# Placement of the first pair's early operand splits inside the second block's feature-tile loop

A Trainium2 kernel in Tile, reviewed for correctness before it was run.

## The reference

~~~python
import numpy as np
import jax
import jax.numpy as jnp
def _softmax(x, axis=-1):
    return jax.nn.softmax(x, axis=axis)
def _gelu(x):
    return jax.nn.gelu(x, approximate=True)
def _silu(x):
    return jax.nn.silu(x)
def _sigmoid(x):
    return jax.nn.sigmoid(x)
def _layernorm(x, axis=-1, eps=1e-05):
    m = jnp.mean(x, axis=axis, keepdims=True)
    v = jnp.var(x, axis=axis, keepdims=True)
    return (x - m) / jnp.sqrt(v + eps)
def _scatter_add(tgt, idx, src, axis=0):
    return tgt.at[idx].add(src)
def _segment_sum(src, seg, n):
    return jax.ops.segment_sum(src, seg, n)
kernel_name = 'mk_prb_d1_jaxref_r2_013e1a'
def setup_inputs(seed: int=0):
    np.random.seed(seed)
    _w = jnp.asarray
    def _L0_attn_setup():
        import jax, jax.numpy as jnp
        import numpy as np
        H = 2048
        D = H // 4
        key = jax.random.key(seed)
        k1, k2, k3, k4, k5 = jax.random.split(key, 5)
        x = jax.random.normal(k1, (4, 2048, H), dtype=jnp.float32)
        s_in = 1.0 / np.sqrt(H)
        Wqkv = jax.random.normal(k2, (H, 3 * D), dtype=jnp.float32) * s_in
        bqkv = jax.random.normal(k3, (3 * D,), dtype=jnp.float32) * 0.01
        Wo = jax.random.normal(k4, (D, H), dtype=jnp.float32) * (1.0 / np.sqrt(D))
        bo = jax.random.normal(k5, (H,), dtype=jnp.float32) * 0.01
        return {'x': x, 'Wqkv': Wqkv, 'bqkv': bqkv, 'Wo': Wo, 'bo': bo}
    _L0_attn_in = _L0_attn_setup()
    def _L0_ffn_setup():
        import jax, jax.numpy as jnp
        import numpy as np
        IN_F = 2048
        OUT_F = 2048
        RANK = 8
        NUM_EXPERTS = 64
        TOP_K = 16
        ROUTER_DIM = 16
        ALPHA = 32
        SCALING = ALPHA / TOP_K
        BOTTLENECK = NUM_EXPERTS * RANK
        key = jax.random.key(seed)
        ks = jax.random.split(key, 5)
        x = jax.random.normal(ks[0], (4, 2048, IN_F), dtype=jnp.float32)
        bound_a = float(np.sqrt(6.0 / IN_F))
        A_w = jax.random.uniform(ks[1], (BOTTLENECK, IN_F), jnp.float32, -bound_a, bound_a)
        B_w = jax.random.normal(ks[2], (OUT_F, BOTTLENECK), dtype=jnp.float32) * 0.02
        Wq_w = jax.random.normal(ks[3], (ROUTER_DIM, IN_F), dtype=jnp.float32) * 0.02
        keys = jax.random.normal(ks[4], (NUM_EXPERTS, ROUTER_DIM), dtype=jnp.float32) * 0.01
        return {'x': x, 'A_w': A_w, 'B_w': B_w, 'Wq_w': Wq_w, 'keys': keys}
    _L0_ffn_in = _L0_ffn_setup()
    _d = {'L0_attn_x': _L0_attn_in['x'], 'L0_attn_Wqkv': _L0_attn_in['Wqkv'], 'L0_attn_bqkv': _L0_attn_in['bqkv'], 'L0_attn_Wo': _L0_attn_in['Wo'], 'L0_attn_bo': _L0_attn_in['bo'], 'L0_ffn_A_w': _L0_ffn_in['A_w'], 'L0_ffn_B_w': _L0_ffn_in['B_w'], 'L0_ffn_Wq_w': _L0_ffn_in['Wq_w'], 'L0_ffn_keys': _L0_ffn_in['keys']}
    _x0 = _d['L0_attn_x']
    _d['L0_attn_x'] = jax.random.normal(jax.random.fold_in(jax.random.key(seed), 1), (2, 2048, 2048), dtype=_x0.dtype)
    del _x0
    return _d
def reference(L0_attn_x, L0_attn_Wqkv, L0_attn_bqkv, L0_attn_Wo, L0_attn_bo, L0_ffn_A_w, L0_ffn_B_w, L0_ffn_Wq_w, L0_ffn_keys):
    def _L0_attn_ref(x, Wqkv, bqkv, Wo, bo):
        import jax, jax.numpy as jnp
        import numpy as np
        H = 2048
        D = H // 4
        B, S, C = x.shape
        d = C // 4
        qkv = jnp.einsum('bsc,cf->bsf', x, Wqkv) + bqkv
        qkv = qkv.reshape(B, S, 3, d)
        q, k, v = (qkv[:, :, 0], qkv[:, :, 1], qkv[:, :, 2])
        scale = 1.0 / jnp.sqrt(jnp.float32(d)).astype(x.dtype)
        attn = jnp.einsum('bqd,bkd->bqk', q, k) * scale
        attn = jax.nn.softmax(attn, axis=-1)
        out = jnp.einsum('bqk,bkd->bqd', attn, v)
        return jnp.einsum('bqd,dc->bqc', out, Wo) + bo
    def _L0_ffn_ref(x, A_w, B_w, Wq_w, keys):
        import jax, jax.numpy as jnp
        import numpy as np
        IN_F = 2048
        OUT_F = 2048
        RANK = 8
        NUM_EXPERTS = 64
        TOP_K = 16
        ROUTER_DIM = 16
        ALPHA = 32
        SCALING = ALPHA / TOP_K
        BOTTLENECK = NUM_EXPERTS * RANK
        q = jnp.einsum('bsd,rd->bsr', x, Wq_w)
        scores = jnp.einsum('bsr,er->bse', q, keys)
        top_vals, top_idx = jax.lax.top_k(scores, TOP_K)
        top_w = jax.nn.softmax(top_vals, axis=-1)
        gate = jnp.sum(jax.nn.one_hot(top_idx, NUM_EXPERTS, dtype=top_w.dtype) * top_w[..., None], axis=-2)
        z = jnp.einsum('bsd,nd->bsn', x, A_w)
        z = z.reshape(*z.shape[:-1], NUM_EXPERTS, RANK)
        z_gated = (z * gate[..., None]).reshape(*z.shape[:-2], BOTTLENECK)
        out = jnp.einsum('bsn,on->bso', z_gated, B_w) * SCALING
        return out
    x = L0_attn_x
    xn = _layernorm(x, axis=-1)
    x = x + _L0_attn_ref(xn, L0_attn_Wqkv, L0_attn_bqkv, L0_attn_Wo, L0_attn_bo) + _L0_ffn_ref(xn, L0_ffn_A_w, L0_ffn_B_w, L0_ffn_Wq_w, L0_ffn_keys)
    return x
_drawn_inputs = setup_inputs
def setup_inputs(seed=0):
    import zlib
    import numpy as np
    out = dict(_drawn_inputs(seed))
    spreads = {}
    factors = {'L0_attn_bqkv': 5.802, 'L0_attn_bo': 5.737}
    for name, (base, spread) in spreads.items():
        noise = np.random.default_rng([zlib.crc32(name.encode()), seed]).standard_normal(out[name].shape)
        drawn = base * np.exp(spread * noise) if base else spread * noise
        out[name] = jnp.asarray(drawn.astype(out[name].dtype))
    for name, factor in factors.items():
        out[name] = (out[name] * factor).astype(out[name].dtype)
    return out
~~~

## The kernel before

This version deadlocked:

~~~text
DeadlockException: Deadlock detected!
Tile qr_5508 (needed by I-5509, InstMemset from kernel.py::221) is waiting for a slot of tag 'qr' (without tag= or offset=, a tile's tag is its name) of pool 'const' (bufs=1); all of that tag's slots are held by qr_4296.
Tile wu_3720 (needed by I-3721, InstDMACopy from kernel.py::437) is waiting for a slot of tag 'B36' of pool 'sb' (bufs=1); all of that tag's slots are held by t_3716.
Tile pw_3832 (needed by I-3833, InstDMACopy from kernel.py::501) is waiting for a slot of tag 'G7' of pool 'sb' (bufs=1); all of that tag's slots are held by wh_3769.
Tile xq_3881 (needed by I-3882, InstDMACopy from kernel.py::514) is waiting for a slot of tag 'B20' of pool 'sb' (bufs=1); all of that tag's slots are held by xh_2049.
Tile xq_3883 (needed by I-3884, InstDMACopy from kernel.py::514) is waiting for a slot of tag 'B21' of pool 'sb' (bufs=1); all of that tag's slots are held by xh_2056.
Tile xq_3885 (needed by I-3886, InstDMACopy from kernel.py::514) is waiting for a slot of tag 'B0' of pool 'sb' (bufs=1); all of that tag's slots are held by xh_2063.
Tile xq_3887 (needed by I-3888, InstDMACopy from kernel.py::514) is waiting for a slot of tag 'B1' of pool 'sb' (bufs=1); all of that tag's slots are held by xh_2070.
Tile pw_3999 (needed by I-4000, InstDMACopy from kernel.py::501) is waiting for a slot of tag 'G8' of pool 'sb' (bufs=1); all of that tag's slots are held by pw_3874.
[cut]
~~~

Parts that the change does not touch are left out, as marked.

~~~python
from contextlib import ExitStack
import concourse.bass as bass
import concourse.tile as tile
from concourse import mybir
from concourse.masks import make_identity
from concourse._compat import with_exitstack
F32 = mybir.dt.float32
FR = mybir.dt.float32r
AF = mybir.ActivationFunctionType
ALU = mybir.AluOpType
AX = mybir.AxisListType
PSUM = bass.MemoryType.PSUM
DRAM = bass.MemoryType.DRAM
P = 128
C = 2048
NCH = C // P
D = 512
ND = D // P
NE = 64
RANK = 8
RD = 16
TOPK = 16
T = 512
NT = T // P
VH = (D + RD) // 2
EPS = 1e-5
SCALE = 1.0 / (512.0 ** 0.5)
LOW = -3.0e38
LAG = 20
def raw(ap):
    return ap.bitcast(F32)
class Ring:
    def __init__(self, pool, *tags):
        self.pool, self.tags, self.n = pool, tags, 0
    def __call__(self, shape, dtype, name):
# ... lines 36 to 40 left out
        whole = self.pool.tile([shape[0], n], dtype, name=name, tag=t, bufs=1)
# ... lines 42 to 47 left out
PASSES = ((1, 0), (0, 1), (0, 0))
@with_exitstack
def attn_ffn_kernel(ctx: ExitStack, tc, x, xT, wq, wv, wob, bqk, bv, bo, keysT, out):
    nc = tc.nc
    NTOK = x.shape[0]
    SEQ = 2048
    NB = NTOK // T
    BPB = SEQ // T
    NK = SEQ // P
    KC = 2 * ND
    HC = NCH // 2
    NFP = 6
    dram = ctx.enter_context(tc.tile_pool(name="scratch", bufs=1, space=DRAM))
    const = ctx.enter_context(tc.tile_pool(name="const", bufs=1))
    sb = ctx.enter_context(tc.tile_pool(name="sb", bufs=1))
    psum = ctx.enter_context(tc.tile_pool(name="psum", bufs=1, space=PSUM))
# ... lines 64 to 73 left out
    for tag, words in order:
        sb.tile([P, words], F32, name=f"slot{tag}", tag=tag, bufs=1)
    def acc():
        return psum.tile([P, T], F32, name="acc", tag="acc", bufs=7)
    def misc(shape=None):
        return psum.tile(shape or [P, T], F32, name="misc", tag="misc", bufs=1)
    ident = const.tile([P, P], F32, name="ident")
    make_identity(nc, ident)
    nhalf = const.tile([P, NT], F32, name="nhalf")
# ... lines 83 to 93 left out
    def product(ps, st, mv, first, end):
        for n, (a_, b_) in enumerate(PASSES):
            last["pe"] = nc.tensor.matmul(
                ps, st(a_), mv(b_), start=first and n == 0, stop=end and n == 2
            )
    def scratch(name, n):
        return [dram.tile([P, 2, T], F32, name=f"{name}{j}") for j in range(n)]
# ... lines 101 to 103 left out
    oz_d = [dram.tile([2, ND, P, T], F32, name=f"oz_d{i}") for i in range(NB)]
    sq_d = [[dram.tile([P, HC * P], F32, name=f"sq_d{k}_{fp}") for fp in range(NFP)] for k in range(4)]
    sv_d = [[dram.tile([P, HC // 2, VH], F32, name=f"sv_d{k}_{g}") for g in range(2)] for k in range(4)]
    tw_d = [[dram.tile([P, 2, 2, T], F32, name=f"tw_d{p}_{kk}") for kk in range(ND)] for p in range(2)]
# ... lines 108 to 129 left out
    bv_sb = const.tile([P, ND], F32, name="bv_sb")
    kblk = const.tile([P, NT, NE], F32, name="kblk")
    bqk_sb = const.tile([P, 2 * ND], F32, name="bqk_sb")
# ... lines 133 to 138 left out
    def rstd(dst, var, n):
        ve = const.tile([P, NT], F32, name="ve", bufs=2)
# ... lines 141 to 150 left out
    def stats_steps(i, r, cols, out):
        part = {}
        def rows(t):
            if t == 0:
                part["mv"] = const.tile([P, NT, 2], F32, name="mv", bufs=2)
            mv = part["mv"]
            st = const.tile([P, 4, 6], F32, name="st6", bufs=2)
# ... lines 158 to 163 left out
        def finish_():
            mv = part["mv"]
            mr = const.tile([P, 2, NT], F32, name="mr", bufs=2)
# ... lines 167 to 170 left out
            ts = const.tile([2 * NT, P], F32, name="ts", bufs=1)
            nc.scalar.copy(ts, pt)
            sd = dram.tile([2 * NT, P], F32, name=f"sd{i}")
# ... lines 174 to 218 left out
    def router_in():
        qr = const.tile([P, NT, 32], F32, name="qr", bufs=1)
        nc.gpsimd.memset(qr, 0.0)
        return qr
    def values(i, xn, steps):
        qr = router_in()
        for h in range(2):
            ps = [acc() for t in range(NT)]
            for c2 in range(NCH // 2):
                wh = wv_piece(h, c2)
                for cc in range(2):
                    c = 2 * c2 + cc
                    for t in range(NT):
# ... lines 232 to 235 left out
                        )
                if steps and c2 % 3 == 1:
                    with behind("sp", "pe"):
                        steps.pop(0)()
# ... lines 240 to 243 left out
    def first_block():
        xs0 = [r_xs, r_xs, r_xs] + [big(j) for j in range(16, 21)]
        xn = [r_xh([P, 2, T], FR, "xh") for c in range(NCH)]
        rows, mv = {}, const.tile([P, NT, 2], F32, name="mv", bufs=2)
        rs = const.tile([P, NT], F32, name="rs")
# ... lines 249 to 257 left out
        def normal(t):
            st = const.tile([P, 4, 6], F32, name="st6", bufs=2)
# ... lines 260 to 358 left out
    def choose(qT):
# ... lines 360 to 367 left out
        m8 = const.tile([P, NT, 2, 8], F32, name="m8")
# ... lines 369 to 378 left out
        sm = const.tile([P, NT], F32, name="sm")
# ... lines 380 to 386 left out
    def gates(i, wk):
# ... lines 388 to 394 left out
        gd = dram.tile([NE, RANK, T], F32, name=f"gd{i}")
# ... lines 396 to 473 left out
    PHASES = ("P1", "P2", "P6", "P5", "P3", "P7", "P4")
    WHERE = {"P1": (0, 0), "P2": (0, 1), "P4": (1, 1), "P5": 0, "P6": 1, "P7": 2, "P3": 3}
    GROUPS = ((10, 11, 12, 13), (16, 17, 18, 19), (20, 21, 0, 1), (2, 3, 4, 5))
    T_SLOTS = (14, 15, 30, 31, 22, 23, 24, 36, 34, 35, 32, 33)
    PAIRS = range(1, NB // 2)
    NCP = HC // 2
    xg, tsp, gfs, stat_steps = {}, {}, {}, {}
    ITEMS = {
# ... lines 482 to 505 left out
    def x_steps(j, ch, a):
# ... lines 507 to 523 left out
            [lambda cp=cp: norm(cp) for cp in range(NCP)],
        )
    def split_steps(j, ph, ch, a):
        def one(cp):
            t = xg[j, ch, a, cp]
            hi, lo = (r_t([P, 2, T], FR, "t") for k in range(2))
            split_hi(hi, t)
            split_lo(lo, t, hi)
            tsp[j, ph, cp] = hi, lo
        return [lambda cp=cp: one(cp) for cp in range(NCP)]
    def sum_steps(j, eng, to, x0, x1, op):
        def one(cp):
            eng.tensor_tensor(xg[(j, *to, cp)], xg[(j, *x0, cp)], xg[(j, *x1, cp)], op)
        return [lambda cp=cp: one(cp) for cp in range(NCP)]
    def mixed(*lists):
        n = max(map(len, lists))
        return [
            st for k in range(n) for ls in lists
            for st in ls[k * len(ls) // n : (k + 1) * len(ls) // n]
        ]
    def beside(j, ph):
        b00, b01, b10, b11 = (0, 0), (0, 1), (1, 0), (1, 1)
        more = j + 1 in PAIRS
        s0, s1 = stat_steps.get(2 * j + 2), stat_steps.get(2 * j + 3)
        if ph == "P1":
            t3 = sum_steps(j, nc.vector, b01, b11, b01, ALU.subtract)
            if j > PAIRS[0]:
                return mixed(
                    split_steps(j, "P2", *b10), x_steps(j, *b01)[1], x_steps(j, *b11)[1], t3
                )
            q = [x_steps(j, *b) for b in (b10, b01, b11)]
            loads = [st for k in range(3) for st in q[k][0]]
            return loads + mixed(q[0][1], split_steps(j, "P2", *b10)) + mixed(q[1][1], q[2][1])
        if ph == "P2":
            t3 = sum_steps(j, nc.vector, b01, b11, b01, ALU.subtract) if j == PAIRS[0] else []
            return mixed(
                t3, sum_steps(j, nc.vector, b00, b01, b00, ALU.add), split_steps(j, "P6", *b00)
            )
        if ph == "P6":
            return mixed(
                sum_steps(j, nc.vector, b10, b10, b00, ALU.subtract),
                sum_steps(j, nc.vector, b00, b11, b00, ALU.subtract), split_steps(j, "P5", *b00),
                s0[:NT] if more else [],
            )
        if ph == "P5":
            steps = mixed(split_steps(j, "P3", *b11), s1[:NT] if more else [])
            return steps[:2] + s0[NT:] + steps[2:] if more else steps
        if ph == "P3":
            n = x_steps(j + 1, *b00) if more else ([], [])
            steps = mixed(split_steps(j, "P7", *b01), n[1][:2])
            return n[0] + (s1[NT:] if more else []) + steps
        if ph == "P7":
            n = x_steps(j + 1, *b10) if more else ([], [])
            return n[0] + mixed(split_steps(j, "P4", *b10), n[1][:2])
        if more:
            return (
                x_steps(j + 1, *b01)[0] + x_steps(j + 1, *b11)[0] + x_steps(j + 1, *b00)[1][2:]
                + mixed(split_steps(j + 1, "P1", *b00), x_steps(j + 1, *b10)[1][2:])
            )
        return []
    XU, YU, XV, YV = {}, {}, {}, {}
    def phase_out(j, ph, it, ps, qr, gx):
        i0, i1 = 2 * j, 2 * j + 1
        if it == "V":
            t_of = [(t, p[:, :VH]) for t, p in enumerate(ps)]
            X_, Y_ = XV, YV
            if ph == "P1":
                X_[j] = r_xv([P, NT, VH], F32, "xv")
            if ph == "P5":
                Y_[j] = [r_yv([P, 2, VH], F32, "yv") for k in range(2)]
            x_at = lambda t: X_[j][:, t, :]
            y_at = lambda t: Y_[j][t // 2][:, t % 2, :]
        else:
            t_of = [(it, ps)]
            if ph == "P1" and it % 2 == 0:
                XU[j, it // 2] = r_xu([P, 2, T], F32, "xu")
            if ph == "P5" and it % 2 == 0:
                g = GROUPS[0 if j % 2 else 3]
                YU[j, it // 2] = big(g[it // 2])([P, 2, T], F32, "yu")
            x_at = lambda f: XU[j, f // 2][:, f % 2, :]
            y_at = lambda f: YU[j, f // 2][:, f % 2, :]
        def result(i, h, n, p, u):
            if it == "V":
                values_out(i, n, h, r_vs, qr, p, u)
            else:
                feature_out(i, ND * (n // 2) + 2 * h + n % 2, p, gx, u)
        if it == "V" and ph in ("P2", "P3"):
            for n, p in t_of:
                u = x_at(n) if ph == "P2" else y_at(n)
                nc.vector.tensor_tensor(qr[:, n, :RD], p[:, :RD], u[:, :RD], ALU.add)
        for n, p in t_of:
            if ph == "P1":
                nc.scalar.copy(x_at(n), p)
            elif ph == "P2":
                result(i0, 0, n, p, x_at(n))
            elif ph == "P6":
                nc.vector.tensor_tensor(x_at(n), x_at(n), p, ALU.add)
            elif ph == "P5":
                nc.vector.tensor_tensor(y_at(n), x_at(n), p, ALU.add)
            elif ph == "P3":
                result(i1, 0, n, p, y_at(n))
            elif ph == "P7":
                result(i1, 1, n, p, y_at(n))
                nc.vector.tensor_tensor(x_at(n), x_at(n), p, ALU.add)
            else:
                result(i0, 1, n, p, x_at(n))
    def phase(j, ph, n):
        steps = beside(j, ph)
        ops = [tsp[j, ph, cp] for cp in range(NCP)]
        qr, gx = None, {}
        i = 2 * j + (ph in ("P3", "P7"))
        for m, it in enumerate(ITEMS[ph]):
            ps = [acc() for t in range(NT)] if it == "V" else acc()
            for g in range(2 if it == "V" else 1):
                w = ready.pop(n)
                n += 1
                if it != "V":
                    for c in range(HC):
                        product(
                            ps, lambda a: w[a][:, c * P : (c + 1) * P],
                            lambda b: ops[c // 2][b][:, c % 2, :], c == 0, c == HC - 1,
                        )
                else:
                    for cc in range(HC // 2):
                        c = g * HC // 2 + cc
                        for t in range(NT):
                            sl = slice(t * P, (t + 1) * P)
                            product(
                                ps[t][:, :VH], lambda a: ops[c // 2][a][:, c % 2, sl],
                                lambda b: w[b][:, cc, :], c == 0, c == HC - 1,
                            )
                fetch(n + 1)
            flush()
            if it == "V" and ph in ("P2", "P3"):
                qr = router_in()
            if it == NFP - 2:
                if qr is not None:
                    with behind("pe"):
                        gfs[i] = gates(i, wk)
                h = ph in ("P7", "P4")
                gx = {2 * h + k: gate(gfs[i], 2 * h + k) for k in range(2)} if ph in ("P2", "P3", "P7", "P4") else {}
            phase_out(j, ph, it, ps, qr, gx)
            if qr is not None and it in (0, 1):
                with behind("pe"):
                    if it == 0:
                        qT = router(qr)
                    else:
                        wk = choose(qT)
            for st in steps[m * len(steps) // 7 : (m + 1) * len(steps) // 7]:
                with behind("sp", "pe", "dve"):
                    st()
        return n
    NSTEP = NB * NK
    kt, qt, S, pt_, M, L, av, rl_ = {}, {}, {}, {}, {}, {}, {}, {}
    def load_k(b, kb):
        for dc in range(ND):
            t = r_kt([P, 2, T], FR, "kt")
            nc.sync.dma_start(raw(t), k_d[b * BPB + kb][dc])
            kt[b, kb, dc] = t
    def load_q(blk):
        for dc in range(ND):
            t = r_qt([P, 2, T], FR, "qt")
            nc.sync.dma_start(raw(t), q_d[blk][dc])
            qt[blk, dc] = t
    xn, qr = first_block()
    tile_of = lambda fp, fh: ND * (fp // 2) + 2 * fh + fp % 2
    for i in range(2):
        if i:
            s2 = stats_steps(2, r_xs, 1024, mbs)
            qr = values(i, xn, s2[:NT])
        nxt, gx, held, vsum = None, {}, {}, None
        pairs = [(0, True), (1, False), (2, True), (3, False), (4, True), (5, False)]
        if i:
            pairs = [(1, True), (0, False), (3, True), (2, False), (5, True), (4, False)]
        order = [(fp, fh, summed) for fp, summed in pairs for fh in range(2)]
        todo = {}
        if i == 0:
            s1 = stats_steps(1, r_xs, 1024, mbs)
            todo = {3: s1[:2], 4: s1[2:4], 7: s1[4:]}
        else:
            s3, q = stats_steps(3, r_xs, 1024, mbs), x_steps(1, 0, 0)
            todo = {1: s3[:2] + s2[4:], 2: s3[2:4], 4: q[0], 5: s3[4:], 6: q[1][:2], 7: q[1][2:]}
        for k, (fp, fh, summed) in enumerate(order):
            f = tile_of(fp, fh)
            with behind("pe"):
                if k == 1:
                    qT = router(qr)
                if k == 2:
                    wk = choose(qT)
                if k == 4:
                    gf = gates(i, wk)
            if f >= 2 * ND:
                gx[f - 2 * ND] = gate(gf, f - 2 * ND)
            with behind("sp", "pe"):
                for st in todo.get(k, []):
                    st()
            if k == 3 * ND - 1 and i == 0:
                nxt = norm(1, mbs[1])
            if k == 8 and i:
                r_t = big(*T_SLOTS)
            if k >= 8 and i:
                split_steps(1, "P1", 0, 0)[k - 8]()
            if (i, k) in ((0, 6), (1, 2), (1, 6), (1, 10)):
                m = 0 if i == 0 else 1 + k // 4
                vsum = m, value_sums_in(m)
            held[fh] = ftile(i, f, xn, gx)
            if fh == 1 and summed:
                flat = lambda w: w.rearrange("p k f -> p (k f)")
                four_sums(*(flat(w) for w in held[0] + held[1]), lambda n: sq_d[n][fp])
            if fh == 1 and vsum:
                value_sums(*vsum)
                vsum = None
        xn = nxt
    r_ph = wide(0, 1, 2, 3, 4, 5)
    r_pw = wide(8, 9, 7)
    r_xr = half(7, 8)
    r_xu = big(6, 7, 8)
    r_xv = wide(6)
    r_yv = mid(2, 3)
    r_vs = mid(0, 1)
    r_ev = big(27, 28, 29, 9)
    fetch(0)
    fetch(1)
    n = 0
    for b in range(4, NB):
        stat_steps[b] = stats_steps(b, r_xr, 512, mbs)
    for j in PAIRS:
        for ph in PHASES:
            if j == PAIRS[-1] and ph == "P7":
                sA, sB, sC, sD = GROUPS
                r_kt = big(*sC, *sB, *T_SLOTS[:8])
                r_qt = big(*sD, 6, 7, 8, 9)
            if j == PAIRS[-1] and ph == "P4":
                load_q(0)
                load_k(0, 0)
                load_k(0, 1)
            n = phase(j, ph, n)
    s_slots = [*sA, *T_SLOTS[8:], 27, 28]
    r_sp = big(*s_slots)
    r_M = half(0, 1)
    r_mt = half(2)
    r_mq = half(3)
    r_mbc = half(4)
    r_L = half(5, 6)
    r_rl = half(7)
    r_ot = half(8)
    r_oo = mid(0, 1, 2)
    r_tw = Ring(sb, "B25", "B26", "B29", "G8", "G9")
    r_ph = wide(0, 1, 2, 3)
    r_vt = wide(4, 5, 6, 7)
    ones = mid(2)([P, P], F32, "ones")
    nc.vector.memset(ones, 1.0)
    onesr = const.tile([P, P], FR, name="onesr")
    nc.scalar.copy(onesr, ones)
    NQ = T // 32
    mr32 = const.tile([P, 32], F32, name="mr32")
    nc.vector.memset(mr32, 0.0)
    mrT = const.tile([P, 32], F32, name="mrT")
    mhl = const.tile([32 + NQ, 32], FR, name="mhl")
    nc.vector.memset(raw(mhl), 0.0)
    pick = const.tile([32 + NQ, NQ], F32, name="pick")
    nc.vector.tensor_tensor(
        pick, ident[: 32 + NQ, :NQ], ident[: 32 + NQ, 32 : 32 + NQ], ALU.add
    )
    def score(s):
        blk, k = divmod(s, NK)
        b = blk // BPB
        ps = acc()
        sl = slice((k % NT) * P, (k % NT + 1) * P)
        for dc in range(ND):
            product(
                ps, lambda a: kt[b, k // NT, dc][:, a, sl], lambda c: qt[blk, dc][:, c, :],
                dc == 0, dc == ND - 1,
            )
        if s % 2 == 0:
            S[s + 1] = r_sp([P, 2, T], F32, "sp")
            st = S[s + 1][:, 0, :]
        else:
            st = S[s][:, 1, :]
        nc.scalar.copy(st, ps)
        S[s] = st
        if k == 1:
            M[blk] = r_M([P, T], F32, "M")
            nc.vector.tensor_tensor(M[blk], S[s - 1], st, ALU.max)
        elif k > 1:
            nc.vector.tensor_tensor(M[blk], M[blk], st, ALU.max)
    def maxes(blk):
        mt = r_mt([P, T], F32, "mt")
        nc.vector.transpose(mt, M[blk])
        nc.vector.tensor_reduce(
            mr32[:, :NQ], mt.rearrange("p (a i) -> p a i", i=32), AX.X, ALU.max
        )
        nc.vector.transpose(mrT, mr32)
        m16 = const.tile([NQ, 32], F32, name="m16", bufs=2)
        nc.vector.tensor_tensor(m16, mrT[:NQ], mrT[32 : 32 + NQ], ALU.max)
        nc.vector.tensor_tensor(m16, m16, mrT[64 : 64 + NQ], ALU.max)
        nc.vector.tensor_tensor(m16, m16, mrT[96 : 96 + NQ], ALU.max)
        nc.vector.tensor_copy(mhl[:NQ], m16)
        nc.vector.tensor_tensor(mhl[32 : 32 + NQ], m16, raw(mhl[:NQ]), ALU.subtract)
        mq = r_mq([32 + NQ, NQ, 32], FR, "mq")
        nc.vector.tensor_tensor(
            mq,
            raw(mhl).unsqueeze(1).to_broadcast([32 + NQ, NQ, 32]),
            pick.unsqueeze(2).to_broadcast([32 + NQ, NQ, 32]),
            ALU.mult,
        )
        M[blk] = mq
    def spread(blk):
        pm = misc()
        nc.tensor.matmul(
            pm, onesr[: 32 + NQ], M[blk].rearrange("p a i -> p (a i)"), start=True, stop=True
        )
        M[blk] = r_mbc([P, T], F32, "mbc")
        nc.scalar.copy(M[blk], pm)
    def soft(s):
        blk, k = divmod(s, NK)
        st = S[s]
        nc.vector.tensor_tensor(st, st, M[blk], ALU.subtract)
        nc.scalar.activation(st, st, AF.Exp, scale=SCALE)
        ph = r_ph([P, 2, T], FR, "ph")
        split_hi(ph[:, 0, :], st)
        split_lo(ph[:, 1, :], st, ph[:, 0, :])
        pt_[s] = ph
        if k == 1:
            L[blk] = r_L([P, T], F32, "L")
            nc.vector.tensor_tensor(L[blk], S[s - 1], st, ALU.add)
        elif k > 1:
            nc.vector.tensor_tensor(L[blk], L[blk], st, ALU.add)
    def weigh(s):
        blk, k = divmod(s, NK)
        b = blk // BPB
        if k == 0:
            av[blk] = [acc() for d in range(ND)]
        vt = r_vt([P, 2, D], FR, "vt")
        last["sp"] = nc.sync.dma_start(raw(vt), v_d[b * BPB + k // NT][k % NT])
        ph = pt_[s]
        for d in range(ND):
            sl = slice(d * P, (d + 1) * P)
            product(
                av[blk][d], lambda a: vt[:, a, sl], lambda c: ph[:, c, :], k == 0, k == NK - 1
            )
        if k == NK - 2:
            lh, ll = r_ot([P, T], FR, "ls"), mid(3)([P, T], FR, "ls")
            split_hi(lh, L[blk])
            split_lo(ll, L[blk], lh)
            with behind("pe"):
                pl = misc()
                nc.tensor.matmul(pl, onesr, ll, start=True, stop=False)
                nc.tensor.matmul(pl, onesr, lh, start=False, stop=True)
            rl_[blk] = r_rl([P, T], F32, "rl")
            nc.vector.reciprocal(rl_[blk], pl)
        if k == NK - 1:
            rl = rl_[blk]
            for d in range(ND):
                ot = r_oo([P, T], F32, "ot")
                nc.vector.tensor_tensor(ot, av[blk][d], rl, ALU.mult)
                nc.scalar.activation(ot, ot, AF.Identity, bias=bv_sb[:, d : d + 1])
                nc.sync.dma_start(oz_at(blk, 1, d), ot)
    STEPS = ("P1", "P2", "P6", "P5", "P3", "P7", "P4")
    TH = 256
    NH = T // TH
    NA = TH // P
    tw, S_, U, xo, bo_bc = {}, {}, {}, {}, {}
    X = {}
    def combos(p, kk):
        w0, w1, t12 = (r_tw([P, 2, T], F32, "tw") for a in range(3))
        nc.sync.dma_start(w0, wob[:, kk, 2 * p : 2 * p + 2, :])
        nc.sync.dma_start(w1, wob[:, ND + kk, 2 * p : 2 * p + 2, :])
        nc.gpsimd.tensor_tensor(t12[:, 0, :], w0[:, 1, :], w0[:, 0, :], ALU.subtract)
        nc.gpsimd.tensor_tensor(t12[:, 1, :], w1[:, 1, :], t12[:, 0, :], ALU.subtract)
        nc.gpsimd.tensor_tensor(w1[:, 1, :], w1[:, 1, :], w0[:, 1, :], ALU.subtract)
        nc.gpsimd.tensor_tensor(w1[:, 0, :], t12[:, 1, :], w1[:, 0, :], ALU.subtract)
        store(tw_d[p][kk][:, 0], t12)
        store(tw_d[p][kk][:, 1], w1)
    def moving(p, step, kk):
        def load():
            ws = tw[p, step, kk] = r_wo([P, 2, T], F32, "wo")
            n = 2 * p
            if step in ("P1", "P2", "P3"):
                k0, c = {"P1": (kk, n), "P2": (ND + kk, n), "P3": (ND + kk, n + 1)}[step]
                nc.sync.dma_start(ws, wob[:, k0 : k0 + 2, c, :])
            else:
                a, b = {"P5": (0, 0), "P6": (0, 1), "P4": (1, 0), "P7": (1, 1)}[step]
                for k in range(2):
                    nc.sync.dma_start(ws[:, k, :], tw_d[p][kk + k][:, a, b, :])
        def split():
            ws = tw[p, step, kk]
            hi, lo = (r_tm[STEPS.index(step)]([P, 2, T], FR, "wb") for k in range(2))
            split_hi(hi, ws)
            split_lo(lo, ws, hi)
            for k in range(2):
                tw[p, step, kk + k] = hi[:, k, :], lo[:, k, :]
        return load, split
    def load_x(g):
        j, h = divmod(g, NH)
        for a, b in ((0, 0), (0, 1), (1, 0), (1, 1)):
            t = r_x([P, ND, TH], F32, "xz")
            nc.sync.dma_start(
                t, oz_d[2 * j + a][b, :, :, h * TH : (h + 1) * TH].rearrange("k p t -> p k t")
            )
            X[g, a, b] = t
    def stationary(q, step):
        g = q % (NB // 2 * NH)
        x = {(a, b): X[g, a, b] for a in range(2) for b in range(2)}
        if step == "P2":
            X[g, "S1"] = r_x([P, ND, TH], F32, "xz")
            nc.vector.tensor_tensor(X[g, "S1"], x[1, 0], x[1, 1], ALU.add)
# ... lines 931 to 935 left out
        src = {
            "P1": x[0, 0], "P2": x[0, 1], "P6": x[0, 0], "P5": X.get((g, "S1")),
            "P3": x[0, 1], "P7": x[1, 0], "P4": x[1, 1],
        }[step]
# ... lines 940 to 966 left out
    def multiply(q, step, t, ps=None):
# ... lines 968 to 971 left out
        for kk in range(ND):
            st, mv = S_[q, step], tw[p, step, kk]
            for n, (a_, b_) in enumerate(PASSES):
                nc.tensor.matmul(
                    ps, st[a_][:, kk, sl], mv[b_],
                    start=not more and kk == 0 and n == 0, stop=kk == ND - 1 and n == 2,
                    skip_group_check=more,
                )
        return ps
    def combine(q, step, t, ps):
        if step == "P1":
            if t == 0:
                unit[0] = r_u([P, NA, T], F32, "u")
# ... lines 985 to 1007 left out
    NG = NB // 2 * NH
    unit = {}
    jobs = [(q, step) for q in range(2 * NG) for step in STEPS]
    def ahead(n):
        if n >= len(jobs):
            return
        q, step = jobs[n]
        if step == "P1":
            load_x(q % NG) if q < 2 * NG else None
        stationary(q, step)
# ... lines 1018 to 1020 left out
    for s in range(NSTEP + LAG):
        blk, k = divmod(s, NK)
        if s < NSTEP:
            score(s)
            if k == 3 and blk + 1 < NB:
                load_q(blk + 1)
            if blk % BPB == BPB - 1 and k % NT == NT - 1 and blk + 1 < NB:
                load_k(blk // BPB + 1, k // NT)
        if s % 8 == 3 and pending:
            with behind("sp"):
                flush()
        if LAG < s < LAG + 8 * 2 * ND and s % 8 == 4:
            n = (s - LAG) // 8
            with behind("sp"):
# ... lines 1035 to 1074 left out
    for q in range(2 * NG):
# ... lines 1076 to 1079 left out
        for n, step in enumerate(STEPS):
            if q == 0 and 1 <= n <= 3:
                for kk in range(0, ND, 2):
                    for part in moving(0, STEPS[n + 3], kk):
# ... lines 1084 to 1087 left out
            for t in range(NA):
                ps = multiply(q, step, t, bank.get(t) if step == "P2" else None)
                if step == "P1":
                    bank[t] = ps
                combine(q, step, t, ps)
            if n + 3 + 7 * q >= 3:
                ahead(7 * q + n + 3)
            if q == NG - 1 and n == 0:
                load_bo(1)
            m = n + 7 * q - 7 * (NG - 1)
# ... lines 1098 to 1103 left out
def kernel(**inputs):
# ... lines 1105 to 1135 left out
    args = [nc.dram_tensor(k, v.shape, mybir.dt.from_np(v.dtype), kind="ExternalInput").ap() for k, v in data.items()]
    args.append(nc.dram_tensor("out_y", (ntok, C), F32, kind="ExternalOutput").ap())
# ... lines 1138 to 1142 left out
~~~

## The change

The kernel runs the first blocks' projections as plain feature tiles and the later block pairs as seven-product Winograd phases. To let phase P1 of pair 1 start at once, its four operand splits are done during the last four feature tiles of block 1, in the slots listed in `T_SLOTS`. The change issues each split after that trip's `ftile` call instead of before it. A feature tile's weight loads thus take their slots first, and the long-lived split operands take them once those loads are spent.

~~~diff
--- before.py
+++ after.py
@@ -720,14 +720,14 @@
             if k == 3 * ND - 1 and i == 0:
                 nxt = norm(1, mbs[1])
             if k == 8 and i:
                 r_t = big(*T_SLOTS)
-            if k >= 8 and i:
-                split_steps(1, "P1", 0, 0)[k - 8]()
             if (i, k) in ((0, 6), (1, 2), (1, 6), (1, 10)):
                 m = 0 if i == 0 else 1 + k // 4
                 vsum = m, value_sums_in(m)
             held[fh] = ftile(i, f, xn, gx)
+            if k >= 8 and i:
+                split_steps(1, "P1", 0, 0)[k - 8]()
             if fh == 1 and summed:
                 flat = lambda w: w.rearrange("p k f -> p (k f)")
                 four_sums(*(flat(w) for w in held[0] + held[1]), lambda n: sq_d[n][fp])
             if fh == 1 and vsum:
~~~

## The check

The check is the build for the chip, then a run in the instruction-level simulator with its race detector on. The run must end, and the outputs must be finite and agree with the reference within bounds. The ways it can end:

A. it passes
B. a data race: two accesses to the same memory (SBUF, PSUM or DRAM) that nothing orders, a PSUM bank conflict among them
C. a semaphore race: a wait that different increments can meet, or an increment or clear that is not ordered with a wait and can change what the wait sees
D. deadlock or hang: instructions wait on each other for ever, whether the build finds the cycle, the simulator stops, or the run times out
E. NaN or inf turns up in an output or on the way
F. wrong values: finite, but they differ from the reference by more than the check allows
G. a read of memory that was never written or still holds another tile's data, or an access out of bounds
H. the build refuses the kernel: no space, an operand or instruction that the hardware rules do not allow, or a check of the builder such as low-precision accumulation
I. the chip stops the program with an error

## The review, before the run

**The earlier cycle.** `HC = 8` and `NCP = 4`, and each `one(cp)` takes two slots. Trips k=8, 9, 10 and 11 therefore take B14/B15, B30/B31, B22/B23 and B24/B36. `t_3716` is the `lo` half of cp=3 at k=11, in B36. `wu_3720` has the next few ids, so it is a weight load of `ftile` at k=11. The split tile lives until P1's last matmul. The accumulators share one tag of seven and are first written in code order, so P1 cannot pass the blocked feature tile. That closes the cycle.

**Other reported waits.**
- `xq_3881` to `xq_3887` wait for `xh` slots. These hold the normalised input, which block 1's last feature tile still has to read.
- `pw_3832` waits on G7 behind `wh_3769`, apparently a weight half of the same stuck tile, since its id lies about 49 past `wu_3720`.
- `pw_3999` waits behind `pw_3874`, whose split needs a `ph` slot held by P1 items that cannot run.
- `qr_5508` waits for `qr_4296`, P2's router tile.

All of these fit one root. No `wu` with a lower id appears in the visible list, so the splits at k=8 to 10 do not seem to block later weight loads.

**After the change.** At k=11 every `wu` of the tile is first written before the two `t` tiles. This trip is `(4, False)`, so `four_sums` does not run on `held`, which adds no reader. The `wu` in B36 dies after its own use, and then `t` takes the slot. For k=8 to 10 the move only lets `ftile`, and at k=10 `value_sums_in` too, go first. If one of its tiles shares a tag with that trip's split, the split waits for `four_sums` or `value_sums`, neither of which reads `tsp`.

**Data order.** The splits read `xg[1,0,0,cp]`. It is loaded at k=4 (`q[0]`) and normalised at k=6 and 7, after block 2's statistics finish at k=1 (`s2[4:]`). `r_t` is still bound at k==8 before first use, and index `k - 8` runs 0..3. P1 reads `tsp` later. No tile is read before it is written.

**Ring arithmetic downstream.** Each phase uses 8 of 12 `T_SLOTS`, so a pair uses 56 and three pairs use 168 = 14·12. The change leaves that count alone. P2's splits take indices 8..11 and then 0..3. The last four wait for P1's own matmuls, which do not depend on them.

**Group reuse.** Pair 1 has b00 in group 0, b10 in 1, b01 in 2 and b11 in 3.
- `YU` takes group 0 in P5, after b00's last split.
- The next pair's b00 load in P3 follows b11's split, and its b10 load in P7 follows b01's split. Its b01 load in P4 follows b10's split, and its b11 load in P4 follows `YU`'s last read in P7.
- At the end, `r_kt` on `sC`/`sB` and `r_qt` on `sD` fall on groups already spent.

**Algebra.** b01 becomes B11−B01 and b00 becomes B00+B11−B01. Then b10 becomes B10 minus that, and b00 becomes B01−B00. These are T3, T2, −T4 and T1. The combinations in `phase_out` match Winograd's form if the weight sums carry the matching signs. The change touches no numerics.

**PSUM and races.** Seven `acc` plus one `misc` make eight banks, matching the Trainium skill's PSUM page. No bank moves, and Tile supplies the semaphores. The splits write ordinary pool tiles, so their dependencies are tracked.

**Least trusted place.** `value_sums` at k=11 still comes after the split into B24/B36. If its result tiles used either tag, they would wait for P1, and P1's V item may need the `sv_d` it writes. Its rings are in the omitted code, and the deadlock list is cut. The scheduler also stopped at this point, so the build has not yet confirmed the later phases in this arrangement. A second slot cycle is the main remaining risk. The visible later slot reuse gives no sign of one.

Chances: A 0.63, B 0.02, C 0.01, D 0.23, E 0.01, F 0.05, G 0.02, H 0.02, I 0.01.

Forecast: A

## The result

The version produced NaN or inf.

~~~text
NonfiniteError: tw_d0_0_269 has 65536 nan elements, 100%
~~~

## The repair

A later version passed the same check. Against the failing version:

~~~diff
--- before.py
+++ after.py
@@ -1023,19 +1023,19 @@
         if s < NSTEP:
             score(s)
             if k == 3 and blk + 1 < NB:
                 load_q(blk + 1)
             if blk % BPB == BPB - 1 and k % NT == NT - 1 and blk + 1 < NB:
                 load_k(blk // BPB + 1, k // NT)
         if s % 8 == 3 and pending:
             with behind("sp"):
                 flush()
-        if LAG < s < LAG + 8 * 2 * ND and s % 8 == 4:
+        if LAG <= s < LAG + 8 * 2 * ND and s % 8 == 4:
             n = (s - LAG) // 8
             with behind("sp"):
                 combos(n // ND, n % ND)
         if 1 <= blk <= NB:
             if k == 0:
                 maxes(blk - 1)
             if k == (1 if blk < NB else 2):
                 with behind("pe"):
                     spread(blk - 1)
~~~

## Why

**The fault.** One task in the attention loop is never issued. The weight combinations for the Winograd output projection are built by these lines:

`if LAG < s < LAG + 8 * 2 * ND and s % 8 == 4:`
`n = (s - LAG) // 8`
`combos(n // ND, n % ND)`

`LAG = 20` and `ND = 4`, so the condition is 20 < s < 84 with s % 8 == 4. The trips that meet it are s = 28, 36, 44, 52, 60, 68 and 76. They give n = 1 to 7, which is seven calls. `tw_d` holds `2 * ND` = 8 tensors.

The trip that would give n = 0 is s = 20. It lies on the grid, because 20 % 8 = 4, but the strict `LAG < s` shuts it out. The other end adds no trip in its place: s = 84 is on the grid too, but outside the window, and would give n = 8.

So `combos(0, 0)` is never called, and `tw_d[0][0]` is never written. That tensor is named by `f"tw_d{p}_{kk}"` with p = 0 and kk = 0, which is the `tw_d0_0` of the message.

**How the message comes about.** `moving(0, step, 0)` loads it for steps P5, P6, P4 and P7:

`nc.sync.dma_start(ws[:, k, :], tw_d[p][kk + k][:, a, b, :])`

One such slice is `[P, T]` = 128 · 512 = 65536 elements, the count in the message. The whole tensor `[P, 2, 2, T]` would be 262144. Memory that was never written holds NaN in the simulator, hence "100%".

At bottom this is a read of unwritten scratch. It surfaced as a nonfinite value.

**Relation to the change.** The change under review moves the splits after `ftile`. It does not touch the `combos` schedule, and the faulty line stands in the deadlocked version as well. That version stopped with a deadlock, so the fault could not show. This run got as far as data, so the deadlock did not come back and the older fault was the next to appear.

**The repair.** The diff has one altered line: `LAG < s` becomes `LAG <= s`. The trips are now s = 20, 28, ..., 76 and n = 0 to 7. `combos(0, 0)` runs at s = 20 and writes both halves of `tw_d[0][0]` through its two `store` calls.

This is a cure: the missing data is now computed, and nothing is masked or filled. The rest of the diff is context. The version with this line passed, comparison with the reference included, so the seven other combinations and the moved splits needed no further change.

**Not settled.** The message does not say which of the four slices was read first. It also does not show how far the NaN would have spread. By the indexing in `combos` and `moving`, p = 0 covers the first two column groups of the output weights, but most of `combine` is left out. Why the lower bound was strict is not shown. A window of that form holds eight grid points for LAG = 19, for example, and only seven for LAG = 20.

## On a chip

Yes, it would do harm: the code never writes `tw_d[0][0]`, so on a chip the projection would multiply by whatever that scratch memory held, and the output would be wrong, perhaps finite and without an error. This rests on the code alone; no chip run is shown.

## The review in hindsight

The review was right about the change itself: the deadlock it traced did not return. It missed the fault because it did not count the `combos` calls, which the change does not touch.

"No tile is read before it is written." closes a paragraph about `xg` and `tsp`, and no such check was made for `tw_d`. That scratch was not matched, writer against reader. "The change touches no numerics." was true but no evidence for the values, since the version before had stopped at the deadlock and tested none.

The review did say that "the build has not yet confirmed the later phases", yet named "A second slot cycle" as the main remaining risk. NaN got 0.01 and an unwritten read 0.02.

The algebra paragraph treated `phase_out`, whose weight sums go through `sq_d` and `sv_d`. It did not turn to the second Winograd product, the output projection, whose weight sums `combos` makes. Asking the same of that product would have led to the call of `combos`. With `LAG = 20`, `ND = 4` and the printed condition, listing s gives 28 to 76. That is seven calls with n = 1 to 7 for eight tensors, and n = 0 is absent.

## What to carry to other kernels

When a version has so far only deadlocked in the build, nothing it computes has been tested, so review the whole kernel and not only the lines that clear the deadlock. For work spread over a loop by a window and a modulus, list the trips that fire and compare their number and their first and last index with the buffers to be filled. Look at both ends of the window where the start constant itself lies on the modulus grid. For each scratch tensor, match every index that is read with a call that writes it.
